# A change to a kernel

A Trainium2 kernel in Tile for eight cores. Each change is traced through the code before it is run; then its result is given, and at the end why.

## The inputs

From the reference program:

~~~python
kernel_name = 'mk_adj_preln_d1_adj_r2_ccd68d'
_drawn_inputs = setup_float32
def setup_float32(seed: int=0):
    np.random.seed(seed)
    _w = jnp.asarray
    def _rec_inputs():
        import jax
        import jax.numpy as jnp
        _gk = jax.random.key(0)
        x = -9.806e-05 + 1 * jax.random.normal(jax.random.fold_in(_gk, 1), (4096, 64), jnp.float32)
        _a = jax.random.bernoulli(jax.random.fold_in(_gk, 2), 0.00390625, (4096, 4096))
        _a = jnp.logical_or(_a, jnp.swapaxes(_a, -1, -2))
        _a = jnp.logical_or(_a, jnp.eye(4096, dtype=bool))
        _af = _a.astype(jnp.float32)
        adj = _af
        return (x, adj)
    x, adj = _rec_inputs()
    def _L0_gnn_setup():
        import jax, jax.numpy as jnp
        import numpy as np
        N, D_IN, D_OUT = (4096, 64, 64)
        MAX_NEIGH = 100
        DECAY = 0.5
        key = jax.random.key(0)
        k1, k2, k3, k4 = jax.random.split(key, 4)
        stdv = 1.0 / np.sqrt(D_OUT)
        inputs = {'input': jax.random.normal(k1, (N, D_IN), dtype=jnp.float32), 'adj': jax.random.randint(k2, (N, N), 0, 2).astype(jnp.float32), 'weight': jax.random.uniform(k3, (D_IN, D_OUT), minval=-stdv, maxval=stdv, dtype=jnp.float32), 'bias': jax.random.uniform(k4, (D_OUT,), minval=-stdv, maxval=stdv, dtype=jnp.float32)}
        return inputs
    _L0_gnn_all = _L0_gnn_setup()
    _L0_gnn_in = {k: v for k, v in _L0_gnn_all.items() if k in ('weight', 'bias')}
    del _L0_gnn_all
    return {'x': x, 'adj': adj, 'L0_gnn_weight': _L0_gnn_in['weight'], 'L0_gnn_bias': _L0_gnn_in['bias']}
def setup_float32(seed=0):
    import zlib
    import numpy as np
    out = dict(_drawn_inputs(seed))
    spreads = {}
    factors = {}
    for name, (base, spread) in spreads.items():
        noise = np.random.default_rng([zlib.crc32(name.encode()), seed]).standard_normal(out[name].shape)
        drawn = base * np.exp(spread * noise) if base else spread * noise
        out[name] = jnp.asarray(drawn.astype(out[name].dtype))
    for name, factor in factors.items():
        out[name] = (out[name] * factor).astype(out[name].dtype)
    return out
def setup_inputs():
    return {k: jnp.asarray(v).astype(jnp.bfloat16) for k, v in setup_float32(0).items()}
~~~

## The kernel

This version passes the check below.

~~~python
import concourse.bass as bass
from concourse import mybir
BF = mybir.dt.bfloat16
F32 = mybir.dt.float32
I16 = mybir.dt.int16
ALU = mybir.AluOpType
ACTF = mybir.ActivationFunctionType
ENG = mybir.EngineType
def input_shard_spec():
    return {"adj": (("core_a", "core_b", "hbm"), None)}
def kernel(tc, ins, outs):
    nc = tc.nc
    x, adj, wt, bias = ins["x"], ins["adj"], ins["L0_gnn_weight"], ins["L0_gnn_bias"]
    out = outs[0]
    R = 512
    NB = 32
    groups = [(30, 2), (26, 4), (22, 4), (18, 4), (14, 4), (10, 4), (6, 4), (2, 4), (0, 2)]
    XAT = 2
    LATE = 3
    TA = 3
    gof = {lo + k: gi for gi, (lo, n) in enumerate(groups) for k in range(n)}
    with tc.sbuf_pool(name="sb", bufs=1) as sb, tc.psum_pool(name="ps", bufs=1) as ps:
        xt = sb.tile([128, 2048], BF, name="xt")
        raw = {}
        def load(gi):
            lo, n = groups[gi]
            raw[gi] = sb.tile([128, n, R], BF, name=f"raw{gi}")
            nc.sync.dma_start_transpose(out=raw[gi][:], in_=adj[:, lo * 128:(lo + n) * 128])
        with tc.manual_schedule(engines={ENG.SP}):
            for gi in range(len(groups)):
                if gi == XAT:
                    nc.sync.dma_start_transpose(
                        out=xt[:].rearrange("p (c r) -> p c r", c=1),
                        in_=x[:, :].flatten().rearrange("(r c) -> r c", c=128))
                load(gi)
        tri = sb.tile([128, 2, 64], BF, name="tri")
        nc.gpsimd.memset(tri[:], -128.0)
        for par in range(2):
            nc.gpsimd.affine_select(out=tri[:, par, :], in_=tri[:, par, :], pattern=[[-2, 64]],
                                    compare_op=ALU.is_ge, fill=0.0, base=-par, channel_multiplier=1)
            nc.gpsimd.affine_select(out=tri[:, par, :], in_=tri[:, par, :], pattern=[[-2, 64]],
                                    compare_op=ALU.not_equal, fill=12800.0, base=-par, channel_multiplier=1)
        neg = sb.tile([128, 128], BF, name="neg")
        nc.vector.memset(neg[:], -128.0)
        warm = sb.tile([128, 512], BF, name="warm")
        nc.vector.memset(warm[:], 1.0)
        eps = sb.tile([128, 1], F32, name="eps")
        nc.vector.memset(eps[:], 1e-5)
        pre = sb.tile([128, 1], F32, name="pre")
        nc.scalar.activation(pre[:], eps[:], ACTF.Sqrt)
        cen = sb.tile([128, 128], BF, name="cen")
        nc.vector.memset(cen[:], 0.0)
        for q in range(2):
            nc.vector.memset(cen[q * 64:(q + 1) * 64, q * 64:(q + 1) * 64], -1.0 / 64)
        nc.gpsimd.affine_select(out=cen[:], in_=cen[:], pattern=[[-1, 128]],
                                compare_op=ALU.not_equal, fill=63.0 / 64, base=0, channel_multiplier=1)
        wv = sb.tile([128, 65], BF, name="wv")
        nc.vector.memset(wv[:, 64:65], 1.0 / 64)
        for q in range(2):
            nc.scalar.dma_start(out=wv[q * 64:(q + 1) * 64, 0:64], in_=wt[:, :])
        bb = sb.tile([128, 64], BF, name="bb")
        nc.scalar.dma_start(out=bb[:], in_=bias[:].unsqueeze(0).to_broadcast([128, 64]))
        pid = nc.gpsimd.partition_id()
        xr = sb.tile([128, 4, 64], BF, name="xr")
        nc.gpsimd.dma_start(out=xr[:], in_=x[bass.ds(pid * R, R), :].rearrange("(p t) d -> p t d", t=4))
        xb = sb.tile([128, 4, 64], F32, name="xb")
        nc.gpsimd.tensor_tensor(out=xb[:], in0=xr[:], in1=bb[:].unsqueeze(1).to_broadcast([128, 4, 64]), op=ALU.add)
        sup = [sb.tile([128, n, 64], BF, name=f"sup{n0}") for n0, n in [(25, 7), (18, 7), (11, 7), (4, 7), (0, 4)]]
        accA = ps.tile([128, TA, 64], F32, name="accA")
        bankB = ps.tile([128, 512], F32, name="bankB")
        accB = bankB[:, 0:(4 - TA) * 64].rearrange("p (t d) -> p t d", d=64)
        hr = [sb.tile([128, 512], BF, name=f"hr{q}") for q in range(4)]
        hq = [sb.tile([128, 512], BF, name=f"hq{q}") for q in range(4)]
        cps = {}
        def center(q):
            cps[q] = ps.tile([128, 512], F32, name="c", tag="wk", bufs=6)
            nc.tensor.matmul(cps[q][:], lhsT=cen[:], rhs=xt[:, q * 512:(q + 1) * 512], start=True, stop=True)
        def rectify(q, eng):
            if eng is not nc.scalar:
                eng.tensor_scalar(out=hr[q][:], in0=cps[q][:], scalar1=0.0, scalar2=None, op0=ALU.max)
            else:
                nc.scalar.activation(hr[q][:], cps[q][:], ACTF.Relu)
        def square(q):
            nc.scalar.activation(hq[q][:], cps[q][:], ACTF.Square)
        sups = [(25, 7), (18, 7), (11, 7), (4, 7), (0, 4)]
        sps, rss = {}, {}
        def sup_mm(i):
            b0, n = sups[i]
            s = sps[i] = ps.tile([128, n, 65], F32, name="s", tag="wk", bufs=6)
            for src, c0, c1 in ((hq, 64, 65), (hr, 0, 64)):
                for k in range(n):
                    q, r = divmod(b0 + k, 8)
                    for par in range(2):
                        rows = slice(par * 64, par * 64 + 64)
                        nc.tensor.matmul(s[rows, k, c0:c1], lhsT=src[q][rows, r * 64:(r + 1) * 64],
                                         rhs=wv[rows, c0:c1], start=(src is hq and k == 0),
                                         stop=(src is hr and k == n - 1), skip_group_check=True)
        def sup_std(i):
            rss[i] = sb.tile([128, sups[i][1]], F32, name=f"sd{i}")
            nc.scalar.activation(rss[i][:], sps[i][:, :, 64], ACTF.Sqrt, bias=eps[:])
        def sup_inv(i):
            sd = rss[i]
            rss[i] = sb.tile([128, sups[i][1]], F32, name=f"rs{i}")
            nc.vector.reciprocal(rss[i][:], sd[:])
        def sup_mul(i):
            b0, n = sups[i]
            nc.vector.tensor_tensor(out=sup[i][:], in0=sps[i][:, :, 0:64],
                                    in1=rss[i][:].unsqueeze(2).to_broadcast([128, n, 64]), op=ALU.mult)
        def sup_of(b):
            for i, (b0, n) in enumerate(sups):
                if b >= b0:
                    return sup[i][:, b - b0, :]
        w, wB = {}, {}
        def out_t(b, t):
            acc, k, first = (accA, t, 0) if t < TA else (accB, t - TA, TA)
            gi = gof[b]
            if gi < LATE:
                lhsT = w[b][:, t::4]
            elif t < TA:
                lhsT = w[b][:, t::TA]
            else:
                lhsT = wB[gi][:, b - groups[gi][0], t - TA::4 - TA]
            nc.tensor.matmul(acc[:, k, :], lhsT=lhsT.bitcast(BF), rhs=sup_of(b), start=(b == NB - 1 and t == first),
                             stop=(b == 0), skip_group_check=True)
        tril = tri[:].rearrange("p a l -> p (a l)")
        every = [sb.tile([128, 8, n, 64], BF, name=f"every{n}") for n in (TA, 4 - TA)]
        oview = out[:, :].rearrange("(r p t) d -> p r t d", r=8, p=128)
        with tc.manual_schedule(engines={ENG.PE, ENG.DVE, ENG.Activation, ENG.Pool}):
            def dummies(k):
                for _ in range(k):
                    nc.tensor.matmul(bankB[:], lhsT=warm[:, 0:128], rhs=warm[:], start=True, stop=True)
            mq, cq, pt = {}, {}, {}
            ready, emitted = [NB], [NB - 1]
            def m(b):
                return mq[gof[b]][:, b - groups[gof[b]][0], :]
            def carry(b):
                return m(31) if b == 30 else cq[gof[b]][:, b - groups[gof[b]][0], :]
            def mask(b, n):
                gi = gof[b]
                lo, total = groups[gi]
                if gi not in mq:
                    mq[gi] = sb.tile([128, total, R], BF, name=f"mq{gi}")
                k = b - n + 1 - lo
                nc.vector.tensor_scalar(out=mq[gi][:, k:k + n, :], in0=raw[gi][:, k:k + n, :], scalar1=0.0,
                                        scalar2=None, op0=ALU.not_equal)
            def slot(b):
                gi = gof[b]
                if gi not in cq:
                    cq[gi] = sb.tile([128, groups[gi][1], R], BF, name=f"cq{gi}")
                return carry(b)
            def add(b):
                if 0 <= b < 30:
                    nc.vector.tensor_tensor(out=slot(b), in0=carry(b + 1), in1=m(b + 1), op=ALU.add)
            two = {}
            def pair(gi):
                lo, n = groups[gi]
                two[gi] = sb.tile([128, R], BF, name=f"two{gi}")
                nc.gpsimd.tensor_tensor(out=two[gi][:], in0=m(lo + 1), in1=m(lo), op=ALU.add)
            def prep(gi, fill=()):
                fill = list(fill)
                def between():
                    if fill:
                        fill.pop(0)()
                lo, n = groups[gi]
                if n == 4:
                    add(lo + 2)
                    between()
                    add(lo + 1)
                    between()
                    nc.gpsimd.tensor_tensor(out=slot(lo), in0=carry(lo + 1), in1=m(lo + 1), op=ALU.add)
                    nc.vector.tensor_tensor(out=slot(lo - 1), in0=carry(lo + 1), in1=two[gi][:], op=ALU.add)
                else:
                    add(lo)
                while fill:
                    between()
            def mm(b):
                full = gof[b] < LATE
                cols = (lambda v: v) if full else (lambda v: v.rearrange("k (p t) -> k p t", t=4)[:, :, 0:TA])
                p = ps.tile([128, R if full else 128 * TA], F32, name="p", tag="wk", bufs=6)
                pt[b] = p[:]
                o = p[:] if full else p[:].rearrange("k (p t) -> k p t", t=TA)
                nc.tensor.matmul(o, lhsT=tril, rhs=cols(m(b)), start=True, stop=(b == NB - 1))
                if b < NB - 1:
                    nc.tensor.matmul(o, lhsT=neg[:], rhs=cols(carry(b)), start=False, stop=True)
            def relu(b):
                t = sb.tile([128, pt[b].shape[-1]], I16, name=f"w{b}")
                w[b] = t[:]
                nc.scalar.activation(w[b], pt[b], ACTF.Relu)
            def late(gi):
                n, q = 4 - TA, groups[gi][1]
                p = ps.tile([128, q, 128 * n], F32, name="pB", tag="wk", bufs=6)
                o = p[:].rearrange("k b (p t) -> k b p t", t=n)
                cols = lambda v: v.rearrange("k b (p t) -> k b p t", t=4)[:, :, :, TA:4]
                nc.tensor.matmul(o, lhsT=tril, rhs=cols(mq[gi][:]), start=True, stop=False)
                nc.tensor.matmul(o, lhsT=neg[:], rhs=cols(cq[gi][:]), start=False, stop=True)
                wB[gi] = sb.tile([128, q, 128 * n], I16, name=f"wB{gi}")
                nc.scalar.activation(wB[gi][:], p[:], ACTF.Relu)
            def late_outs(gi):
                lo, n = groups[gi]
                for b in range(lo + n - 1, lo - 1, -1):
                    for t in range(TA, 4):
                        out_t(b, t)
            def sup_out(i):
                sup_mul(i)
                ready[0] = sups[i][0]
            def outs(b, most=NB):
                for _ in range(most):
                    e = emitted[0]
                    if e >= max(b, ready[0]):
                        for t in range(4 if gof[e] < LATE else TA):
                            out_t(e, t)
                        emitted[0] -= 1
            def block(b, most=2):
                mm(b)
                relu(b)
                outs(b + 2, most)
            dummies(8)
            for b in (31, 30):
                mask(b, 1)
                mm(b)
                relu(b)
            add(29)
            mask(29, 2)
            add(28)
            mask(27, 2)
            for b in range(29, 25, -1):
                mm(b)
                relu(b)
                if b > 26:
                    add(b - 2)
            for q in (3, 2, 1, 0):
                center(q)
            rectify(3, nc.vector)
            rectify(2, nc.vector)
            square(3)
            square(2)
            rectify(1, nc.vector)
            rectify(0, nc.scalar)
            dummies(3)
            mask(25, 4)
            mm(25)
            relu(25)
            add(24)
            mm(24)
            add(23)
            square(1)
            square(0)
            sup_mm(0)
            sup_mm(1)
            sup_std(0)
            sup_std(1)
            add(22)
            relu(24)
            mm(23)
            relu(23)
            sup_inv(0)
            sup_inv(1)
            add(21)
            mm(22)
            sup_out(0)
            relu(22)
            sup_out(1)
            outs(25)
            sup_mm(2)
            sup_mm(3)
            sup_mm(4)
            sup_std(2)
            sup_std(3)
            sup_std(4)
            mask(21, 4)
            pair(3)
            sup_inv(2)
            mm(21)
            relu(21)
            prep(3, [lambda: sup_inv(3), lambda: sup_inv(4), lambda: mask(17, 4)])
            pair(4)
            mm(20)
            relu(20)
            outs(22, 3)
            sup_out(2)
            sup_out(3)
            def halves(gi):
                if gi == len(groups):
                    return []
                lo, n = groups[gi]
                if n == 2:
                    return [lambda: mask(lo + 1, 2)]
                def second():
                    mask(lo + 1, 2)
                    pair(gi)
                return [lambda: mask(lo + 3, 2), second]
            prep(4, halves(5))
            block(19, 3)
            sup_out(4)
            block(18, 2)
            for gi in range(4, len(groups)):
                if gi > 4:
                    prep(gi, halves(gi + 1))
                lo, n = groups[gi]
                for b in range(lo + n - 1, lo - 1, -1):
                    block(b, 2)
            with tc.collective(replica_groups=[list(range(8))], shared_outs=[e[:] for e in every], sems=2) as cc:
                def finish(acc, t0, t1):
                    k = 1 if t0 else 0
                    res = sb.tile([128, (t1 - t0) * 64], BF, name=f"res{k}")
                    nc.vector.scalar_tensor_tensor(out=res[:].rearrange("p (t d) -> p t d", d=64), in0=acc,
                                                   scalar=float(2 ** 27), in1=xb[:, t0:t1, :], op0=ALU.mult, op1=ALU.add)
                    cc.remote_dma_broadcast_einops(every[k][:], res[:].rearrange("p (t d) -> p t d", d=64),
                                                   remote_sem=cc.sems[k], repeat="R p t d -> S p R t d")
                    cc.wait_inc(cc.sems[k], 16, acquire=[every[k][:]])
                    nc.sync.dma_start(out=oview[:, :, t0:t1, :], in_=every[k][:])
                late(LATE)
                outs(0)
                finish(accA[:], 0, TA)
                for gi in range(LATE + 1, len(groups)):
                    late(gi)
                    late_outs(gi - 1)
                late_outs(len(groups) - 1)
                finish(accB, TA, 4)
~~~

## The check

Each version is built for the chip and then run in the instruction-level simulator with its race detector on. The run must end, and the outputs must be finite and agree with the reference within bounds. A version can fail by a data race, a semaphore race, a deadlock, NaN or inf, wrong values, a read of memory that it has not written, or a refusal by the build. The simulator fills memory that was never written with NaN and refuses most reads of bytes that still belong to an earlier tile. Tile gives a tile its slot at its first write; tiles of one tag take their slots in the order in which the code first writes them, while other ready work may be reordered; a deadlock over slots is found when the kernel is built.

## Change 1, to the kernel above

~~~diff
--- before.py
+++ after.py
@@ -135,14 +135,14 @@
                 return mq[gof[b]][:, b - groups[gof[b]][0], :]
             def carry(b):
                 return m(31) if b == 30 else cq[gof[b]][:, b - groups[gof[b]][0], :]
-            def mask(b, n):
+            def mask(b, n, eng=nc.vector):
                 gi = gof[b]
                 lo, total = groups[gi]
                 if gi not in mq:
                     mq[gi] = sb.tile([128, total, R], BF, name=f"mq{gi}")
                 k = b - n + 1 - lo
-                nc.vector.tensor_scalar(out=mq[gi][:, k:k + n, :], in0=raw[gi][:, k:k + n, :], scalar1=0.0,
-                                        scalar2=None, op0=ALU.not_equal)
+                eng.tensor_scalar(out=mq[gi][:, k:k + n, :], in0=raw[gi][:, k:k + n, :], scalar1=0.0,
+                                  scalar2=None, op0=ALU.not_equal)
             def slot(b):
                 gi = gof[b]
                 if gi not in cq:
@@ -151,28 +151,15 @@
             def add(b):
                 if 0 <= b < 30:
                     nc.vector.tensor_tensor(out=slot(b), in0=carry(b + 1), in1=m(b + 1), op=ALU.add)
-            two = {}
-            def pair(gi):
-                lo, n = groups[gi]
-                two[gi] = sb.tile([128, R], BF, name=f"two{gi}")
-                nc.gpsimd.tensor_tensor(out=two[gi][:], in0=m(lo + 1), in1=m(lo), op=ALU.add)
             def prep(gi, fill=()):
                 fill = list(fill)
-                def between():
+                lo, n = groups[gi]
+                for b in range(lo + n - 2, lo - 2, -1):
+                    add(b)
                     if fill:
                         fill.pop(0)()
-                lo, n = groups[gi]
-                if n == 4:
-                    add(lo + 2)
-                    between()
-                    add(lo + 1)
-                    between()
-                    nc.gpsimd.tensor_tensor(out=slot(lo), in0=carry(lo + 1), in1=m(lo + 1), op=ALU.add)
-                    nc.vector.tensor_tensor(out=slot(lo - 1), in0=carry(lo + 1), in1=two[gi][:], op=ALU.add)
-                else:
-                    add(lo)
-                while fill:
-                    between()
+                for f in fill:
+                    f()
             def mm(b):
                 full = gof[b] < LATE
                 cols = (lambda v: v) if full else (lambda v: v.rearrange("k (p t) -> k p t", t=4)[:, :, 0:TA])
@@ -230,35 +217,42 @@
                     add(b - 2)
             for q in (3, 2, 1, 0):
                 center(q)
+            pool = nc.gpsimd
+            for lo, n in groups[2:]:
+                if n == 4:
+                    mask(lo + 2, 1, pool)
+                    mask(lo + 1, 2, pool)
+                else:
+                    mask(lo, n - 1, pool)
             rectify(3, nc.vector)
-            rectify(2, nc.vector)
+            square(2)
+            rectify(2, nc.scalar)
+            rectify(1, nc.vector)
             square(3)
-            square(2)
-            rectify(1, nc.vector)
-            rectify(0, nc.scalar)
-            dummies(3)
-            mask(25, 4)
+            square(1)
+            dummies(4)
+            mask(25, 1)
             mm(25)
             relu(25)
+            rectify(0, nc.vector)
             add(24)
             mm(24)
-            add(23)
-            square(1)
-            square(0)
+            relu(24)
             sup_mm(0)
             sup_mm(1)
             sup_std(0)
             sup_std(1)
-            add(22)
-            relu(24)
+            add(23)
+            square(0)
             mm(23)
             relu(23)
             sup_inv(0)
             sup_inv(1)
+            add(22)
+            sup_out(0)
+            mm(22)
+            relu(22)
             add(21)
-            mm(22)
-            sup_out(0)
-            relu(22)
             sup_out(1)
             outs(25)
             sup_mm(2)
@@ -267,36 +261,21 @@
             sup_std(2)
             sup_std(3)
             sup_std(4)
-            mask(21, 4)
-            pair(3)
-            sup_inv(2)
+            mask(21, 1)
             mm(21)
             relu(21)
-            prep(3, [lambda: sup_inv(3), lambda: sup_inv(4), lambda: mask(17, 4)])
-            pair(4)
+            prep(3, [lambda: sup_inv(2), lambda: sup_inv(3), lambda: sup_inv(4), lambda: mask(17, 1)])
             mm(20)
             relu(20)
             outs(22, 3)
             sup_out(2)
-            sup_out(3)
-            def halves(gi):
-                if gi == len(groups):
-                    return []
+            block(19, 3)
+            prep(4, [lambda: sup_out(3), lambda: sup_out(4), lambda: mask(13, 1)])
+            block(18, 3)
+            for gi in range(4, len(groups)):
                 lo, n = groups[gi]
-                if n == 2:
-                    return [lambda: mask(lo + 1, 2)]
-                def second():
-                    mask(lo + 1, 2)
-                    pair(gi)
-                return [lambda: mask(lo + 3, 2), second]
-            prep(4, halves(5))
-            block(19, 3)
-            sup_out(4)
-            block(18, 2)
-            for gi in range(4, len(groups)):
                 if gi > 4:
-                    prep(gi, halves(gi + 1))
-                lo, n = groups[gi]
+                    prep(gi, [lambda: mask(lo - 1, 1)] if lo else [])
                 for b in range(lo + n - 1, lo - 1, -1):
                     block(b, 2)
             with tc.collective(replica_groups=[list(range(8))], shared_outs=[e[:] for e in every], sems=2) as cc:
~~~

### Trace

1. The hunks, in order.
 - `mask` gains `eng=nc.vector` and issues on `eng`. It touches `mq`, `raw` and index `k`.
 - `two`/`pair` are removed, and `prep` becomes a plain run of `add(b)` on the Vector engine with fillers between. It touches `cq`.
 - A Pool loop masks groups 2 to 8. The order of `rectify`, `square`, `relu`, `add` and `dummies` changes, and `rectify(2)` moves to the Scalar engine. It touches tag `wk`, `hr`, `hq` and `bankB`.
 - `mask(25, 4)` becomes `mask(25, 1)`, and `mask(21, 4)` becomes `mask(21, 1)`.
 - `halves` is removed, the `sup_out` and `block` order changes, and the last loop fills with `mask(lo - 1, 1)`.

2. Is every slice of every `mq` written once? `k = b - n + 1 - lo`. For lo=22 the Pool does `mask(24,1)`, k=2, and `mask(23,2)`, k=0, slices 0 and 1. The Vector engine does `mask(25,1)`, k=3. Groups 18, 14 and 10 have the same Pool pattern, with slice 3 from `mask(21,1)`, `mask(17,1)` and `mask(13,1)`.
 In the last loop, gi=5 (lo=10) runs `mask(9,1)`, which is group (6,4), k=3. gi=6 (lo=6) runs `mask(5,1)`, group (2,4), k=3. gi=7 (lo=2) runs `mask(1,1)`, group (0,2), k=1. The Pool's else branch for (0,2) is `mask(0,1)`, k=0. gi=8 has lo=0 and an empty list. Groups 0 and 1 keep their old masks. All slices are covered, and the two engines write disjoint ones.

3. Does the lambda see the right `lo`? `lambda: mask(lo - 1, 1)` binds the kernel's `lo`, set by `lo, n = groups[gi]` just before `prep`. `prep` has its own `lo`, and the lambda is called inside that same call. The Pool loop also sets the kernel's `lo`, but it ends long before. The value is right.

4. The carry chain. `add(b)` writes slot b from carry(b+1) and m(b+1). Early code gives 29, 28, then 27, 26, 25 from the loop `if b > 26`. The new order then gives 24, 23, 22, 21, each once. `prep(3)`: `range(20, 16, -1)` gives 20, 19, 18, 17. `prep(4)`: 16 to 13. gi=5: 12 to 9. gi=7: `range(4, 0, -1)` gives 4, 3, 2, 1. gi=8: `range(0, -2, -1)` gives 0 and -1, and -1 is dropped by `if 0 <= b < 30`. The old form skipped slots by way of `two[gi]`; the sum carry + m + m is the same, with counts of at most 31, exact in bf16.

5. Is each m(b+1) masked earlier in code than its add? `add(24)` reads m(25): `mask(25, 1)` stands before it. `add(23)` reads m(24), from the Pool loop above. `add(20)` reads m(21): masked before `prep(3)`. `add(16)` reads m(17), masked by the fourth filler of `prep(3)`. `add(12)` reads m(13), the third filler of `prep(4)`. `add(8)` reads m(9), a filler of gi=5. `add(0)` reads m(1), a filler of gi=7. Tile orders Pool write against Vector or TensorE read through its tracked accesses.

6. The matmuls. `mm(24)` follows `add(24)`, `mm(23)` follows `add(23)`, `mm(22)` follows `add(22)`, `mm(21)` follows `add(21)` and `mask(21,1)`, and `mm(20)` follows `prep(3)`. `block(19)` and `block(18)` use carries 19 and 18, also from `prep(3)`. `late(gi)` reads the whole of `mq[gi]` and `cq[gi]`: for gi=3, slots 21 to 18; for gi=8, slots 1 and 0. All are written by step 4.

7. The support path. `sup_mm(0)` covers 25..31, q=3; `sup_mm(1)` covers 18..24, q=2 and 3. `rectify(3)`, `rectify(2)`, `square(2)` and `square(3)` all stand above. `sup_mm(2)` to `(4)` use q=2, 1, 0; `square(1)` is early, `rectify(0)` comes before `sup_mm(0)`, and `square(0)` comes after `sup_std(1)` but before `sup_mm(2)`. So no read of an unwritten `hq[0]`. `sup_inv(2..4)` run as fillers of `prep(3)`; `sup_out(2)` follows it, and `sup_out(3)` and `(4)` are in `prep(4)`.

8. Does `outs` reach a block with no `w` or no support? After `sup_out(1)`, ready=18 and `outs(25)` emits 31..25, all with `relu` done. `outs(22,3)` emits 24..22. `block(19,3)` calls `outs(21,3)` with ready=11 and emits 21 only. `block(18,3)` emits 20, `block(17)` emits 19. Blocks b+2 always have their `w`. At block 9, e=11, ready is already 0. Order of emission keeps `start=(b == NB - 1 ...)` first in each bank.

9. Can six `wk` slots deadlock? Count tiles whose last reader is still to come at each first write. At `p25`: only c0, since c3, c2 and c1 have both reads above. At `p24`: c0. At `s0`, `s1`: c0, then c0 and s0. At `p23`: s0, s1. At `p22`: s1, since `sup_out(0)` precedes it. At `s4`: s2, s3. At `p21` and `p20`: s2, s3, s4. At `p19`: s3, s4. Never more than four are live, below six. Each engine's wait also points only backwards in code order: Scalar `sup_std(0)` waits for TensorE, which waits on `rectify(0)` and `mask(25,1)` on the Vector engine, both above it. No cycle.

10. The Pool queue. The masks wait only for transposes queued on SP, in descending group order, and SP waits for no compute. Nothing above them on Pool depends on them, and the collective comes later. Consecutive Pool masks share no bytes, so the Trainium skill's GPSIMD warning about one Pool instruction reading what another core wrote does not bite.

11. Is the new Pool operand legal? `raw[gi]` and `mq[gi]` are SBUF tiles, so the PSUM ban does not apply. Whether GpSimd takes `tensor_scalar` with `not_equal` on bf16 the Trainium skill does not say outright; its GPSIMD page lists ordinary elementwise work as slower there, not forbidden, and `affine_select` already compares with `not_equal` on this engine. No printed line shows a refusal.

12. PSUM sharing. `rectify(3)` on the Vector engine and `square(3)` on the Scalar engine read one bank. The PSUM page says such reads collide if unsynchronised; Tile serialises same-bank pairs of two engines, and `c` tiles are ordinary Tile tiles. `dummies(4)` writes `bankB` before the first `out_t`, whose `start` clears the bank's bits.

13. Space: `two3` to `two7` go and no tile is added.

14. Weighing. No fault was found. The riskiest new access is the Pool's mask of m(24), read by `add(23)` and `mm(24)`; `mask(lo + 2, 1, pool)` stands above both, and Tile tracks the tile. The residue is a build refusal of the Pool instruction. The forecast is a pass.

Verdict before the run: it passes the check (chance of passing: 88 in 100).

### Result

The version was refused by the build.

~~~text
AssertionError: tensor_scalar on nc.gpsimd: op0=not_equal and op1=bypass must each be one of bypass, add, subtract, mult, max, min, is_equal, is_gt, is_ge, is_le, is_lt, the Pool engine's TENSOR_SCALAR op set (neuron-cc: NCC_IXCG966 "Instruction engine check failed (Pool)"; a bit-vector op pair is a Vector-engine-only form there, NCC_IBIR766). not_equal and the bit-vector ops run on nc.vector.tensor_scalar; divide, pow, mod and abs_max on neither engine's tensor_scalar
~~~

## Trying a fix

The message refuses `tensor_scalar` on `nc.gpsimd` because `op0=not_equal` lies outside the listed Pool set; `op1=bypass` is inside it. Change 1 gave `mask` the parameter `eng` and kept `op0=ALU.not_equal`, so the first refused call is `mask(lo + 2, 1, pool)` for the group (22, 4), and every later Pool mask has the same op. Step 11 argued legality from `affine_select`, whose `compare_op` is another instruction's. A repair must give the Pool a listed form with the same 0 or 1 result, and leave the masks there. Testing `is_equal` with 0.0 twice does so: zero becomes 1 and then 0, anything else becomes 0 and then 1. All calls pass through the body of `mask`, so the one place mends them all, and no positive sign has to be assumed.

~~~diff
--- before.py
+++ after.py
@@ -143,5 +143,5 @@
                 k = b - n + 1 - lo
                 eng.tensor_scalar(out=mq[gi][:, k:k + n, :], in0=raw[gi][:, k:k + n, :], scalar1=0.0,
-                                  scalar2=None, op0=ALU.not_equal)
+                                  scalar2=0.0, op0=ALU.is_equal, op1=ALU.is_equal)
             def slot(b):
                 gi = gof[b]
~~~

Both ops are in the printed Pool set, and the result equals `not_equal` for every input. Tiles, shapes and order stay as they were. The Vector masks take the same pair, a small new risk. The refusal stopped the build early, so a fault in the reordered `wk` uses or the carry chain could still show; a recount finds each mask, add and reader in order and no shortage of slots. Chance of passing: 90 in 100.

The patched version passed the check.

The build accepts the patched version and it passed in the simulator, so both `is_equal` operations are accepted on Pool together and the masks come out right; it was not run on a chip. The patch cures the fault and keeps the masks on Pool, with no order added. It gives up the single-operation form in the Vector masks too, which the message did not require. The one line in `mask` serves every mask.

## Why change 1 failed

The deciding rule comes from the message: on `nc.gpsimd`, each of the two operations of a `tensor_scalar` has to be in the listed set, so one operation outside it is enough for the refusal. Before the change, `mask` issued only through `nc.vector.tensor_scalar`, where the same operation is accepted.

On a chip. The build refuses this version, so no program exists and nothing reaches a chip.

The trace in hindsight. Step 11 went wrong. It reached the right instruction and asked the right question, then closed with "No printed line shows a refusal", which is an absence and not evidence. Its support was that "`affine_select` already compares with `not_equal` on this engine", but that instruction's operations were carried over to `tensor_scalar` unchecked. The other support, that elementwise work on GpSimd is slower and not forbidden, says nothing of which operations `tensor_scalar` accepts.

Before the run, the printed kernel showed Pool computing only with `memset`, `affine_select` and `tensor_tensor` under `ALU.add`. Its only `tensor_scalar` with `not_equal` was written `nc.vector.tensor_scalar`. The moved instruction thus had no precedent on Pool, so step 14 should have kept the refusal as a larger risk than 12 in 100.

A recount of the slices, the carry chain, the `outs` order and the `wk` slots agrees with steps 2, 4, 8 and 9, and the patched version, which keeps all four as they were, passed.

To carry over. When a change puts a `tensor_scalar` on `nc.gpsimd`, check `op0` and `op1` against the operation set for that instruction on Pool; `not_equal` is outside it, even though `affine_select` takes `not_equal` on the same engine.
